# Two-layer stack: mixture-of-experts, bidirectional Mamba, gated feed-forward and causal attention

A Trainium2 kernel in Tile, and a series of changes to it. Each change is traced through the code, then its result is given.

The kernel keeps four sequences of 1,024 tokens in the constant tiles `self.x` and updates each in place through six stages: moe, mamba, moe, ffn, attention and ffn. Each stage is a generator that `run_all` exhausts before the next is traced. Each begins with `layernorm`, which writes a transposed high/low pair `xh` and `xl` in one slot each, so that `mm3` can form three-product matmuls on TensorE. Matmuls go to the PSUM tags `psA`, `psD` and `psM`. VectorE and ScalarE evacuate them into rotating SBUF tags such as `w`, `s8`, `t2` and `unit`, and DRAM tiles hold spilled weights, mamba partial sums and attention rows. The framework orders conflicting accesses to a tile by the order in which they are traced, and a tile takes its slot at its first write.

## The inputs

The reference program's inputs, by name, type and shape:

~~~text
L0_attn_hidden_states: float32 [4, 1024, 128]
L0_attn_in_proj_w: float32 [512, 128]
L0_attn_out_proj_w: float32 [128, 256]
L0_attn_conv_w_f: float32 [256, 4]
L0_attn_conv_b_f: float32 [256]
L0_attn_x_proj_w_f: float32 [40, 256]
L0_attn_dt_proj_w_f: float32 [256, 8]
L0_attn_dt_proj_b_f: float32 [256]
L0_attn_A_log_f: float32 [256, 16]
L0_attn_D_f: float32 [256]
L0_attn_conv_w_r: float32 [256, 4]
L0_attn_conv_b_r: float32 [256]
L0_attn_x_proj_w_r: float32 [40, 256]
L0_attn_dt_proj_w_r: float32 [256, 8]
L0_attn_dt_proj_b_r: float32 [256]
L0_attn_A_log_r: float32 [256, 16]
L0_attn_D_r: float32 [256]
L0_ffn_Wr1: float32 [128, 32]
L0_ffn_br1: float32 [32]
L0_ffn_Wr2: float32 [32, 8]
L0_ffn_br2: float32 [8]
L0_ffn_Ws1: float32 [128, 512]
L0_ffn_bs1: float32 [512]
L0_ffn_Ws2: float32 [512, 128]
L0_ffn_bs2: float32 [128]
L0_ffn_We1: float32 [8, 128, 512]
L0_ffn_be1: float32 [8, 512]
L0_ffn_We2: float32 [8, 512, 128]
L0_ffn_be2: float32 [8, 128]
L1_attn_w_in: float32 [384, 128]
L1_attn_b_in: float32 [384]
L1_attn_w_out: float32 [128, 128]
L1_attn_b_out: float32 [128]
L1_ffn_w1_w: float32 [512, 128]
L1_ffn_w1_s: float32 [512]
L1_ffn_w2_w: float32 [512, 128]
L1_ffn_w2_s: float32 [512]
L1_ffn_h1_w: float32 [512, 512]
L1_ffn_h1_s: float32 [512]
L1_ffn_h2_w: float32 [512, 512]
L1_ffn_h2_s: float32 [512]
L1_ffn_w3_w: float32 [128, 512]
L1_ffn_w3_s: float32 [128]
~~~

## The kernel

This version passes the check below.

~~~python
from contextlib import ExitStack
import concourse.bass as bass
import concourse.tile as tile
from concourse import mybir
from concourse.masks import make_identity
from concourse._compat import with_exitstack
F32 = mybir.dt.float32
F32R = mybir.dt.float32r
BF16 = mybir.dt.bfloat16
I32 = mybir.dt.int32
U32 = mybir.dt.uint32
AF = mybir.ActivationFunctionType
ALU = mybir.AluOpType
AX = mybir.AxisListType
PSUM = bass.MemoryType.PSUM
DRAM = bass.MemoryType.DRAM
P = 128
B, L, C = 4, 1024, 128
NTOK = B * L
TB = 512
NC = L // TB
TPB = TB // P
LT = L // P
EPS = 1e-5
NE, NI = 8, 512
NK = NI // P
NR = 32
NS, NCONV, RANK = 16, 4, 8
NDBL = RANK + 2 * NS
PADL = NCONV - 1
H2 = 2
NH, HD = 16, 8
HG = 4
NG = NH // HG
HS = 32
VW = HD + 1
ATT_SCALE = HD ** -0.5
MASKED = -3.0e38
NPART = 3
QROWS = HD * NPART * NPART
ROWS = 96
MROWS = ROWS + NPART
MV = NCONV + 1 + 1 + NS + 1
W_BUFS = 7
XN_BUFS = 1
S8_BUFS = 6
T2_BUFS = 8
MB_UNITS = 5
BURST = 1
DA_BUFS = 3
BC_BUFS = 4
def as_tiles(ap):
    return ap.rearrange("p (t c) -> p t c", c=C)
class Kernel:
    def __init__(self, ctx, tc, a, out):
        self.tc, self.nc, self.a = tc, tc.nc, a
        nc = self.nc
        self.out = out
        self.const = ctx.enter_context(tc.tile_pool(name="const", bufs=1))
        self.sb = ctx.enter_context(tc.tile_pool(name="sb", bufs=1))
        self.ps = ctx.enter_context(tc.tile_pool(name="ps", bufs=1, space=PSUM))
        self.dr = ctx.enter_context(tc.tile_pool(name="dr", bufs=1, space=DRAM))
        const = self.const
        xin = a["x"].rearrange("(b t p) c -> b p t c", p=P, b=B)
        self.x = []
        for b in range(B):
            t = const.tile([P, LT, C], F32, name=f"x{b}")
            nc.sync.dma_start(t, xin[b])
            self.x.append(t)
        self.ident = const.tile([P, P], F32, name="ident")
        make_identity(nc, self.ident)
        self.spilled = {}
        self.moe_consts()
    def load(self, name, shape, src=None, dtype=F32):
        t = self.const.tile(shape, dtype, name=name)
        self.nc.sync.dma_start(t, self.a[name] if src is None else src)
        return t
    def split(self, hi, lo, src):
        nc = self.nc
        nc.scalar.copy(hi, src)
        nc.vector.tensor_tensor(lo, src, hi.bitcast(F32), ALU.subtract)
    def const_split(self, name, shape, src):
        raw = self.work("w", shape, bufs=W_BUFS)
        self.nc.sync.dma_start(raw, src)
        hi = self.const.tile(shape, F32R, name=name + "_h")
        lo = self.const.tile(shape, F32R, name=name + "_l")
        self.split(hi, lo, raw)
        return hi, lo
    def work(self, tag, shape, dtype=F32, bufs=1):
        return self.sb.tile(shape, dtype, name=tag, tag=tag, bufs=bufs)
    def t2(self, shape, dtype=F32):
        return self.sb.tile(shape, dtype, name="t2", tag="t2", bufs=T2_BUFS)
    def s8(self, shape, dtype=F32):
        return self.sb.tile(shape, dtype, name="s8", tag="s8", bufs=S8_BUFS)
    def bank(self, tag, bufs):
        return self.ps.tile([P, TB], F32, name="ps" + tag, tag="ps" + tag, bufs=bufs)
    def psA(self):
        return self.bank("A", 4)
    def psD(self):
        return self.bank("D", 2)
    def psM(self):
        return self.bank("M", 2)
    def mm3(self, out, w, x, start=True, stop=True):
        mm = self.nc.tensor.matmul
        mm(out, w[1], x[0], start=start, stop=False)
        mm(out, w[0], x[1], start=False, stop=False)
        mm(out, w[0], x[0], start=False, stop=stop)
    def weights(self, key, src, shape=(P, NI)):
        nc, shape = self.nc, list(shape)
        hi = self.work("w", shape, F32R, bufs=W_BUFS)
        lo = self.work("w", shape, F32R, bufs=W_BUFS)
        if key not in self.spilled:
            raw = self.work("w", shape, bufs=W_BUFS)
            nc.sync.dma_start(raw, src)
            self.split(hi, lo, raw)
            d = self.dr.tile([2, *shape], F32, name="spill_" + key)
            nc.sync.dma_start(d[0], hi.bitcast(F32))
            nc.sync.dma_start(d[1], lo.bitcast(F32))
            self.spilled[key] = d
        else:
            d = self.spilled[key]
            nc.sync.dma_start(hi.bitcast(F32), d[0])
            nc.sync.dma_start(lo.bitcast(F32), d[1])
        return hi, lo
    def layernorm(self, b):
        nc, x = self.nc, self.x[b]
        mv = self.work("ln_mv", [P, LT, 2], bufs=2)
        for t in range(LT):
            st = self.work("ln_st", [P, 6], bufs=4)
            nc.vector.bn_stats(st, x[:, t, :])
            nc.vector.bn_aggr(mv[:, t, :], st)
        small = [P, LT]
        v = self.work("ln_v", small, bufs=2)
        nc.vector.tensor_scalar(v, mv[:, :, 1], EPS, None, ALU.add)
        half = self.work("ln_half", small, I32, bufs=2)
        nc.vector.tensor_scalar(half, v.bitcast(I32), 1, None, ALU.logical_shift_right)
        guess = self.work("ln_guess", small, I32, bufs=2)
        nc.vector.tensor_scalar(guess, half, -1.0, float(0x5F3759DF), ALU.mult, ALU.add)
        r = guess.bitcast(F32)
        for _ in range(3):
            q = self.work("ln_q", small, bufs=2)
            nc.vector.tensor_tensor(q, r, r, ALU.mult)
            nc.vector.tensor_tensor(q, q, v, ALU.mult)
            nc.vector.tensor_scalar(q, q, -0.5, 1.5, ALU.mult, ALU.add)
            r2 = self.work("ln_r", small, bufs=4)
            nc.vector.tensor_tensor(r2, r, q, ALU.mult)
            r = r2
        yield 1.0
        xh = self.work("xh", [P, L], F32R, bufs=XN_BUFS)
        xl = self.work("xl", [P, L], F32R, bufs=XN_BUFS)
        for c in range(NC):
            pt = self.psM()
            for i in range(TPB):
                t = c * TPB + i
                xn = self.work("ln_xn", [P, C], bufs=4)
                nc.vector.tensor_scalar(
                    xn, x[:, t, :], mv[:, t, 0:1], r[:, t : t + 1], ALU.subtract, ALU.mult
                )
                nc.tensor.transpose(pt[:, bass.ts(i, P)], xn, self.ident)
            self.split(xh[:, bass.ts(c, TB)], xl[:, bass.ts(c, TB)], pt)
            yield 1.0
        return xh, xl
    def rows(self, b, c):
        return self.x[b][:, c * TPB : (c + 1) * TPB, :]
    def moe_consts(self):
        nc, a, const = self.nc, self.a, self.const
        self.wr1 = self.const_split("wr1", [P, P], a["wr1"])
        self.wr2 = self.load("wr2", [NR + 1, NE])
        self.b1 = self.load("moe_cols", [P, (NE + 1) * NK + 1])
        self.b2 = self.load("moe_b2", [NE + 1, C])
        self.iota = const.tile([P, NE], F32, name="iota")
        for e in range(NE):
            nc.gpsimd.memset(self.iota[:, e : e + 1], float(e - NE))
    def gating(self, lg):
        nc = self.nc
        big = [P, LT, NE]
        def over_experts(s):
            return s.unsqueeze(2).to_broadcast(big)
        def tmp(name, shape=(P, LT)):
            return self.work("g_" + name, list(shape))
        io = self.iota.unsqueeze(1).to_broadcast(big)
        def first_max(src, m, oh):
            nc.vector.tensor_reduce(m, src, AX.X, ALU.max)
            nc.vector.tensor_tensor(oh, src, over_experts(m), ALU.is_equal)
            nc.vector.tensor_tensor(oh, oh, io, ALU.mult)
            at = tmp("at")
            nc.vector.tensor_reduce(at, oh, AX.X, ALU.min)
            nc.vector.tensor_tensor(oh, io, over_experts(at), ALU.is_equal)
        m1, m2 = tmp("m1"), tmp("m2")
        oh1, oh2 = tmp("oh1", big), tmp("oh2", big)
        first_max(lg, m1, oh1)
        rest = tmp("rest", big)
        nc.vector.scalar_tensor_tensor(rest, oh1, MASKED, lg, ALU.mult, ALU.add)
        first_max(rest, m2, oh2)
        ex = tmp("ex", [P, LT, NE + 1])
        nc.vector.tensor_tensor(ex[:, :, :NE], lg, over_experts(m1), ALU.subtract)
        nc.vector.tensor_tensor(ex[:, :, NE], m2, m1, ALU.subtract)
        nc.scalar.activation(ex, ex, AF.Exp)
        s, rs = tmp("s"), tmp("rs")
        nc.vector.tensor_reduce(s, ex[:, :, :NE], AX.X, ALU.add)
        nc.vector.reciprocal(rs, s)
        d = tmp("d")
        nc.vector.scalar_tensor_tensor(d, ex[:, :, NE], -1.0, rs, ALU.add, ALU.mult)
        nc.scalar.activation(d, d, AF.Exp, scale=0.5)
        den, w1, w2 = tmp("den"), tmp("w1"), tmp("w2")
        nc.vector.tensor_scalar(den, d, 1.0, None, ALU.add)
        nc.vector.reciprocal(w1, den)
        nc.vector.tensor_tensor(w2, d, w1, ALU.mult)
        wa = self.work("g_w", [P, LT, NE + 1], bufs=2)
        nc.gpsimd.memset(wa, 1.0)
        nc.vector.tensor_tensor(oh1, oh1, over_experts(w1), ALU.mult)
        nc.vector.tensor_tensor(oh2, oh2, over_experts(w2), ALU.mult)
        nc.vector.tensor_tensor(wa[:, :, 0:NE], oh1, oh2, ALU.add)
        return wa
    def moe(self, b):
        nc, a = self.nc, self.a
        xh, xl = yield from self.layernorm(b)
        lgp = self.psM()[:, : LT * NE].rearrange("p (t e) -> p t e", e=NE)
        for c in range(NC):
            at = bass.ts(c, TB)
            rp = self.psA()
            self.mm3(rp, self.wr1, (xh[:, at], xl[:, at]))
            rT = self.t2([NR + 1, TB])
            nc.gpsimd.memset(rT[NR : NR + 1, :], 1.0)
            nc.scalar.activation(rT[:NR], rp[:NR], AF.Relu, bias=self.b1[:NR, (NE + 1) * NK :])
            for i in range(TPB):
                nc.tensor.matmul(
                    lgp[:, c * TPB + i, :], rT[:, bass.ts(i, P)], self.wr2, start=True, stop=True
                )
            yield 2.0
        lg = self.work("lg", [P, LT, NE])
        nc.vector.tensor_copy(lg, lgp)
        wa = self.gating(lg)
        yield 0.5
        accs = [self.t2([P, TPB, C]) for _ in range(NC)]
        def up(e, c, w1):
            at = bass.ts(c, TB)
            h = self.s8([P, NK, TB])
            for k in range(NK):
                pu = self.psA()
                ks = bass.ts(k, P)
                self.mm3(pu, (w1[0][:, ks], w1[1][:, ks]), (xh[:, at], xl[:, at]))
                nc.scalar.activation(
                    h[:, k, :], pu, AF.Silu, bias=self.b1[:, e * NK + k : e * NK + k + 1]
                )
            return h
        def down(e, c, h, w2):
            acc, rows = accs[c], self.rows(b, c)
            shared = e == NE
            pd = self.psD()
            if shared:
                wp = self.psM()
                for i in range(TPB):
                    nc.tensor.transpose(wp[: NE + 1, bass.ts(i, P)], wa[:, c * TPB + i, :], self.ident)
                wT = self.t2([NE + 1, TB])
                nc.scalar.copy(wT, wp[: NE + 1])
            for i in range(TPB):
                at = bass.ts(i, P)
                for k in range(NK):
                    nc.tensor.matmul(
                        pd[:, at], h[:, k, at], w2[:, k, :],
                        start=(k == 0), stop=(k == NK - 1 and not shared),
                    )
                if shared:
                    nc.tensor.matmul(pd[:, at], wT[:, at], self.b2, start=False, stop=True)
            pd = as_tiles(pd)
            if shared:
                nc.vector.scalar_tensor_tensor(rows, acc, 0.5, rows, ALU.mult, ALU.add)
                nc.vector.scalar_tensor_tensor(rows, pd, 0.5, rows, ALU.mult, ALU.add)
                return
            gate = wa[:, c * TPB : (c + 1) * TPB, e : e + 1].to_broadcast([P, TPB, C])
            if e == 0:
                nc.vector.tensor_tensor(acc, pd, gate, ALU.mult)
                return
            ht = self.t2([P, TPB, C])
            nc.vector.tensor_tensor(ht, pd, gate, ALU.mult)
            nc.gpsimd.tensor_tensor(acc, acc, ht, ALU.add)
        pending = None
        for e in range(NE + 1):
            w1 = self.weights(f"moe{e}", a["ws1"] if e == NE else a["we1"][e])
            w2 = self.work("w", [P, NK, C], bufs=W_BUFS)
            src = a["ws2"] if e == NE else a["we2"][e]
            nc.sync.dma_start(w2, src.rearrange("(k p) c -> p k c", p=P))
            for c in range(NC):
                h = up(e, c, w1)
                yield 2.6
                if pending is not None:
                    down(*pending)
                    yield 3.5
                pending = (e, c, h, w2)
        down(*pending)
        yield 3.5
    def mamba_consts(self):
        nc, a, const = self.nc, self.a, self.const
        self.w_in = self.const_split("w_in", [P, 4 * P], a["in_projT"])
        self.w_out = self.load("w_out", [P, H2, C], a["out_projT"].rearrange("(h p) c -> p h c", p=P))
        self.w_x = self.load(
            "w_x", [P, 2, H2, NDBL], a["x_projT"].rearrange("d (h p) o -> p d h o", p=P)
        )
        self.w_dt = self.load("w_dt", [RANK, 2, H2 * P], a["dt_projT"].rearrange("d r o -> r d o"))
        self.vec = self.load("vec", [P, 2, H2, MV], a["mamba_cols"])
        self.A = const.tile([P, 2, H2, NS], F32, name="A")
        nc.scalar.activation(self.A, self.vec[:, :, :, NCONV + 2 : NCONV + 2 + NS], AF.Exp)
        nc.vector.tensor_scalar(self.A, self.A, -1.0, None, ALU.mult)
    def mamba(self, b):
        nc = self.nc
        xh, xl = yield from self.layernorm(b)
        def wide(tag, bufs):
            return self.work(tag, [P, L], bufs=bufs)
        def unit(n=L):
            return self.work("unit", [P, L + 2 * PADL], bufs=MB_UNITS)[:, :n]
        xp = []
        szd = self.dr.tile([H2, P, L], F32, name=f"sz{b}")
        for h in range(H2):
            t = unit(L + 2 * PADL)
            nc.gpsimd.memset(t[:, 0:PADL], 0.0)
            nc.gpsimd.memset(t[:, PADL + L :], 0.0)
            xp.append(t)
        for o in range(4):
            w = tuple(x[:, bass.ts(o, P)] for x in self.w_in)
            sz = None if o < H2 else unit()
            for c in range(NC):
                at = bass.ts(c, TB)
                p = self.psM()
                self.mm3(p, w, (xh[:, at], xl[:, at]))
                if o < H2:
                    nc.vector.tensor_copy(xp[o][:, PADL + c * TB : PADL + (c + 1) * TB], p)
                else:
                    nc.scalar.activation(sz[:, at], p, AF.Silu)
            if sz is not None:
                nc.sync.dma_start(szd[o - H2], sz)
            yield 1.5
        yd = self.dr.tile([H2, P, L], F32, name=f"yd{b}")
        ud = self.dr.tile([H2, P, L], F32, name=f"ud{b}")
        def convolve(d, h):
            v = self.vec[:, d, h]
            def tap(k):
                at = k if d == 0 else 2 * PADL - k
                return xp[h][:, at : at + L]
            u = wide("mb_u", 2) if d == 0 else unit()
            nc.gpsimd.tensor_scalar(u, tap(0), v[:, 0:1], v[:, NCONV : NCONV + 1], ALU.mult, ALU.add)
            for k in range(1, NCONV):
                nc.vector.scalar_tensor_tensor(u, tap(k), v[:, k : k + 1], u, ALU.mult, ALU.add)
            nc.scalar.activation(u, u, AF.Silu)
            skip = v[:, MV - 1 : MV]
            t = unit()
            nc.gpsimd.tensor_scalar(t, u, skip, 0.0, ALU.mult, ALU.add)
            if d == 0:
                nc.sync.dma_start(yd[h], t)
            else:
                nc.gpsimd.dma_start(out=yd[h], in_=t, accum_op=ALU.add)
                nc.sync.dma_start(ud[h], u)
            return u
        us0 = []
        for h in range(H2):
            us0.append(convolve(0, h))
            yield 3.6
            convolve(1, h)
            yield 3.6
        for d in range(2):
            flip = slice(None) if d == 0 else slice(None, None, -1)
            us = us0
            if d == 1:
                us = [wide("mb_u", 2) for h in range(H2)]
                for h in range(H2):
                    nc.sync.dma_start(us[h], ud[h])
            dbl = unit()[:NDBL]
            for c in range(NC):
                at = bass.ts(c, TB)
                p = self.psM()
                for h in range(H2):
                    nc.tensor.matmul(
                        p[:NDBL], self.w_x[:, d, h, :], us[h][:, at],
                        start=(h == 0), stop=(h == H2 - 1),
                    )
                nc.scalar.copy(dbl[:, at], p[:NDBL])
            bcd = self.dr.tile([NDBL, L], F32, name=f"bc{b}{d}")
            nc.sync.dma_start(bcd, dbl)
            yield 1.0
            dts = [wide(f"dt{h}", 1) for h in range(H2)]
            es = [unit() for h in range(H2)]
            for h in range(H2):
                bias = self.vec[:, d, h, NCONV + 1 : NCONV + 2]
                for c in range(NC):
                    at = bass.ts(c, TB)
                    p = self.psM()
                    nc.tensor.matmul(
                        p, self.w_dt[:, d, bass.ts(h, P)], dbl[:RANK, at], start=True, stop=True
                    )
                    nc.scalar.activation(es[h][:, at], p, AF.Abs, bias=bias)
                    nc.vector.tensor_scalar(dts[h][:, at], p, bias, 0.0, ALU.add, ALU.max)
            for h in range(H2):
                nc.scalar.activation(es[h], es[h], AF.Exp, scale=-1.0)
            yield 2.0
            ws = []
            for h in range(H2):
                w = unit()
                nc.gpsimd.tensor_scalar(w, es[h], 1.0, 1.0, ALU.mult, ALU.add)
                nc.vector.scalar_tensor_tensor(es[h], w, -1.0, es[h], ALU.add, ALU.subtract)
                ws.append(w)
            for h in range(H2):
                nc.scalar.activation(ws[h], ws[h], AF.Ln)
                nc.gpsimd.tensor_tensor(dts[h], dts[h], ws[h], ALU.add)
                nc.gpsimd.tensor_tensor(dts[h], dts[h], es[h], ALU.subtract)
                nc.gpsimd.tensor_tensor(us[h], dts[h], us[h], ALU.mult)
            yield 2.4
            def decays(n0):
                t = self.work("dA", [P, BURST, H2, L], bufs=DA_BUFS)
                for i in range(BURST):
                    for h in range(H2):
                        n = n0 + i
                        nc.scalar.activation(
                            t[:, i, h], dts[h], AF.Exp, scale=self.A[:, d, h, n : n + 1]
                        )
                return t
            ahead = decays(0)
            for n in range(NS):
                if n % BURST == 0:
                    dA = ahead
                    if n + BURST < NS:
                        ahead = decays(n + BURST)
                bc = []
                for row in (RANK + n, RANK + NS + n):
                    t = wide("bc", BC_BUFS)
                    nc.sync.dma_start(t, bcd[row, :].partition_broadcast(P))
                    bc.append(t)
                for h in range(H2):
                    w = unit()
                    nc.vector.tensor_tensor(w, us[h], bc[0], ALU.mult)
                    nc.vector.tensor_tensor_scan(
                        w[:, flip], dA[:, n % BURST, h, flip], w[:, flip], 0.0, ALU.mult, ALU.add
                    )
                    nc.vector.tensor_tensor(w, w, bc[1], ALU.mult)
                    nc.gpsimd.dma_start(out=yd[h], in_=w, accum_op=ALU.add)
                    yield 3.4
        ys = []
        for h in range(H2):
            sz, y = unit(), unit()
            nc.sync.dma_start(sz, szd[h])
            nc.sync.dma_start(y, yd[h])
            nc.vector.tensor_tensor(y, y, sz, ALU.mult)
            ys.append(y)
        for c in range(NC):
            po = self.psM()
            for i in range(TPB):
                at = bass.ts(c * TPB + i, P)
                for h in range(H2):
                    nc.tensor.matmul(
                        po[:, bass.ts(i, P)], ys[h][:, at], self.w_out[:, h, :],
                        start=(h == 0), stop=(h == H2 - 1),
                    )
            rows = self.rows(b, c)
            nc.vector.tensor_tensor(rows, as_tiles(po), rows, ALU.add)
            yield 2.0
    def ffn_consts(self):
        nc, a = self.nc, self.a
        self.cols = self.load("ffn_cols", [P, 4 * NK])
        self.s3 = self.load("s3", [P, C], a["ffn_s3"].partition_broadcast(P))
        nc.vector.tensor_scalar(self.s3, self.s3, 0.5, None, ALU.mult)
    def fscale(self, which, o):
        return self.cols[:, which * NK + o : which * NK + o + 1]
    def ffn(self, b, last=False):
        nc, a = self.nc, self.a
        xh, xl = yield from self.layernorm(b)
        def s8(dtype):
            return self.s8([P, NK, TB], dtype)
        for c in range(NC):
            at = bass.ts(c, TB)
            hh, hl = s8(F32R), s8(F32R)
            w1, w2 = self.weights("f1", a["w1T"]), self.weights("f2", a["w2T"])
            for o in range(NK):
                p1, p2 = self.psA(), self.psA()
                for p, w in ((p1, w1), (p2, w2)):
                    self.mm3(p, tuple(x[:, bass.ts(o, P)] for x in w), (xh[:, at], xl[:, at]))
                g = self.t2([P, TB])
                nc.scalar.activation(g, p1, AF.Silu, scale=self.fscale(0, o))
                f = self.t2([P, TB])
                nc.vector.scalar_tensor_tensor(f, p2, self.fscale(1, o), g, ALU.mult, ALU.mult)
                self.split(hh[:, o, :], hl[:, o, :], f)
                yield 1.3
            for which in (2, 3):
                if which == 2:
                    nh, nl = s8(F32R), s8(F32R)
                else:
                    nh = s8(F32)
                for o in range(NK):
                    p = self.psA()
                    src = a[f"h{which - 1}T"][:, bass.ts(o, P)].rearrange("(k p) n -> p k n", p=P)
                    w = self.weights(f"h{which}{o}", src, (P, NK, P))
                    for k in range(NK):
                        self.mm3(
                            p, (w[0][:, k, :], w[1][:, k, :]), (hh[:, k, :], hl[:, k, :]),
                            start=(k == 0), stop=(k == NK - 1),
                        )
                    if which == 2:
                        f = self.t2([P, TB])
                        nc.scalar.activation(f, p, AF.Gelu, scale=self.fscale(which, o))
                        self.split(nh[:, o, :], nl[:, o, :], f)
                    else:
                        nc.scalar.activation(nh[:, o, :], p, AF.Gelu, scale=self.fscale(which, o))
                    yield 2.6
                hh, hl = nh, nl
            w3 = self.work("w", [P, NK, C], bufs=W_BUFS)
            nc.sync.dma_start(w3, a["w3T"].rearrange("(k p) n -> p k n", p=P))
            po = self.psD()
            for i in range(TPB):
                for k in range(NK):
                    nc.tensor.matmul(
                        po[:, bass.ts(i, P)], hh[:, k, bass.ts(i, P)], w3[:, k, :],
                        start=(k == 0), stop=(k == NK - 1),
                    )
            t = self.t2([P, TPB, C])
            rows = self.rows(b, c)
            nc.vector.tensor_tensor(
                t, as_tiles(po), self.s3.unsqueeze(1).to_broadcast([P, TPB, C]), ALU.mult
            )
            nc.gpsimd.tensor_tensor(rows, rows, t, ALU.add)
            if last:
                o = self.out.rearrange("(b c t p) d -> b c p t d", p=P, b=B, c=NC)
                nc.sync.dma_start(o[b, c], rows)
            yield 3.5
    def attention_consts(self):
        nc, a, const = self.nc, self.a, self.const
        self.wq = self.const_split("wq", [P, P], a["wqT"])
        self.wk = self.const_split("wk", [P, P], a["wkT"])
        self.wv = self.const_split("wv", [P, P], a["wvT"])
        self.wo = self.load("wo", [P, C], a["woT"])
        self.qk_cols = self.load("qk_cols", [P, 2])
        self.bv = self.load("bv", [P, C], a["bv_row"].partition_broadcast(P))
        self.bo = self.load("bo", [P, C], a["bo_row"].partition_broadcast(P))
        self.identb = const.tile([P, P], BF16, name="identb")
        nc.vector.tensor_copy(self.identb, self.ident)
        m = self.t2([P, P])
        nc.gpsimd.memset(m, 0.0)
        nc.gpsimd.affine_select(
            out=m, in_=m, compare_op=ALU.is_ge, fill=MASKED, base=0,
            pattern=[[-1, P]], channel_multiplier=1,
        )
        self.maskb = const.tile([P, P], BF16, name="maskb")
        nc.vector.tensor_copy(self.maskb, m)
    def parts(self, dst, src):
        nc = self.nc
        nc.vector.tensor_copy(dst[0], src)
        nc.vector.tensor_tensor(src, src, dst[0], ALU.subtract)
        nc.vector.tensor_copy(dst[1], src)
        nc.vector.tensor_tensor(dst[2], src, dst[1], ALU.subtract)
    def attention(self, b):
        nc = self.nc
        xh, xl = yield from self.layernorm(b)
        shape = [P, NPART, NPART, L]
        qd = self.dr.tile(shape, BF16, name=f"qd{b}")
        kd = self.dr.tile(shape, BF16, name=f"kd{b}")
        md = self.dr.tile([NG, NPART * HG * LT, P], BF16, name=f"md{b}")
        for is_q, w, d in ((True, self.wq, qd), (False, self.wk, kd)):
            for c in range(NC):
                at = bass.ts(c, TB)
                p = self.psA()
                self.mm3(p, w, (xh[:, at], xl[:, at]))
                f = self.t2([P, TB])
                if is_q:
                    nc.vector.tensor_scalar(f, p, self.qk_cols[:, 0:1], ATT_SCALE, ALU.add, ALU.mult)
                else:
                    nc.scalar.activation(f, p, AF.Identity, bias=self.qk_cols[:, 1:2])
                part = self.work("part", [P, NPART, TB], BF16, bufs=2)
                self.parts([part[:, i, :] for i in range(NPART)], f)
                for i in range(NPART):
                    dst = d[:, i, :, at] if is_q else d[:, :, i, at]
                    nc.sync.dma_start(dst, part[:, i : i + 1, :].to_broadcast([P, NPART, TB]))
                yield 1.0
        v = self.s8([P, LT, NH * VW + HS - VW])
        nc.gpsimd.memset(v, 1.0)
        vh = v[:, :, : NH * VW].rearrange("p t (h w) -> p t h w", w=VW)[:, :, :, :HD]
        for c in range(NC):
            p = self.psA()
            for i in range(TPB):
                at = bass.ts(c * TPB + i, P)
                o = p[:, bass.ts(i, P)]
                nc.tensor.matmul(o, xl[:, at], self.wv[0], start=True, stop=False)
                nc.tensor.matmul(o, xh[:, at], self.wv[1], start=False, stop=False)
                nc.tensor.matmul(o, xh[:, at], self.wv[0], start=False, stop=True)
            shape = [P, TPB, NH, HD]
            nc.vector.tensor_tensor(
                vh[:, c * TPB : (c + 1) * TPB],
                p.rearrange("p (t h d) -> p t h d", h=NH, d=HD),
                self.bv.rearrange("p (h d) -> p h d", d=HD).unsqueeze(1).to_broadcast(shape), ALU.add,
            )
            yield 2.6
        o = self.s8([P, LT, NH, HD])
        qrows = qd.rearrange("(g h d) i j t -> g (d i j) h t", g=NG, h=HG)
        krows = kd.rearrange("(g h d) i j t -> g (d i j) h t", g=NG, h=HG)
        stacks = []
        for i in range(2):
            qs, ks = self.s8([P, HG, L], BF16), self.s8([P, HG, L], BF16)
            for t in (qs, ks):
                nc.gpsimd.memset(t[64:ROWS], 0.0)
            nc.gpsimd.memset(ks[ROWS:MROWS], 1.0)
            stacks.append((qs, ks))
        def fetch(g):
            qs, ks = stacks[g % 2]
            nc.sync.dma_start(qs[:QROWS], qrows[g])
            nc.sync.dma_start(ks[:QROWS], krows[g])
            return qs, ks
        def maxima(g, qs, ks):
            nm = self.work("nm", [P, HG, LT, NC], bufs=2)
            for j in range(HG):
                for qt in range(LT):
                    for c in range(qt // TPB + 1):
                        diag = c == qt // TPB
                        width = (qt % TPB + 1) * P if diag else TB
                        sc = self.psA()
                        nc.tensor.matmul(
                            sc[:, :width], qs[:ROWS, j, bass.ts(qt, P)],
                            ks[:ROWS, j, c * TB : c * TB + width], start=True, stop=not diag,
                        )
                        if diag:
                            nc.tensor.matmul(
                                sc[:, width - P : width], self.identb, self.maskb,
                                start=False, stop=True,
                            )
                        nc.vector.tensor_reduce(
                            nm[:, j, qt, c : c + 1], sc[:, :width], AX.X, ALU.max, negate=True
                        )
                    yield 0.6
            nc.vector.tensor_tensor(
                nm[:, :, TPB:, 0], nm[:, :, TPB:, 0], nm[:, :, TPB:, 1], ALU.min
            )
            nmp = self.work("nmp", [P, NPART, HG, LT], BF16, bufs=2)
            self.parts([nmp[:, i] for i in range(NPART)], nm[:, :, :, 0])
            p = self.psA()
            n = NPART * HG * LT
            nc.tensor.matmul(
                p[:n, :P], nmp.rearrange("p i j t -> p (i j t)"), self.identb, start=True, stop=True
            )
            mx = self.work("mx", [n, P], BF16, bufs=2)
            nc.scalar.copy(mx, p[:n, :P])
            nc.sync.dma_start(md[g], mx)
            nc.sync.dma_start(
                qs[ROWS:MROWS], md[g].rearrange("(i r) q -> i (r q)", i=NPART).rearrange(
                    "i (j t) -> i j t", j=HG
                ),
            )
            yield 0.5
        def weigh(g, qs, ks):
            for c in range(NC):
                pav = self.psD()
                last = (c + 1) * TPB - 1
                for kt in range(last + 1):
                    q0 = max(0, kt * P - c * TB)
                    es = []
                    for j in range(HG):
                        e = self.work("w", [P, TB], bufs=W_BUFS)
                        es.append(e)
                        sc = self.psA()
                        nc.tensor.matmul(
                            sc[:, q0:], ks[:MROWS, j, bass.ts(kt, P)],
                            qs[:MROWS, j, c * TB + q0 : (c + 1) * TB], start=True, stop=True,
                        )
                        nc.scalar.activation(e[:, q0:], sc[:, q0:], AF.Exp)
                        if kt >= c * TPB:
                            tri = e[:, q0 : q0 + P]
                            nc.gpsimd.affine_select(
                                out=tri, in_=tri, compare_op=ALU.is_ge, fill=0.0, base=0,
                                pattern=[[1, P]], channel_multiplier=-1,
                            )
                    for j in range(HG):
                        at = (g * HG + j) * VW
                        nc.tensor.matmul(
                            pav[j * HS : (j + 1) * HS, q0:], v[:, kt, at : at + HS], es[j][:, q0:],
                            start=(kt == 0), stop=(kt == last),
                        )
                    yield 2.0
                av = self.t2([P, TB])
                nc.vector.tensor_copy(av, pav)
                pt = self.psM()
                for i in range(TPB):
                    nc.tensor.transpose(pt[:, bass.ts(i, P)], av[:, bass.ts(i, P)], self.ident)
                pt = pt.rearrange("p (t h s) -> p t h s", h=HG, s=HS)
                rs = self.work("rs", [P, TPB, HG, 1], bufs=2)
                nc.vector.reciprocal(rs, pt[:, :, :, HD : HD + 1])
                nc.vector.tensor_tensor(
                    o[:, c * TPB : (c + 1) * TPB, g * HG : (g + 1) * HG, :],
                    pt[:, :, :, :HD], rs.to_broadcast([P, TPB, HG, HD]), ALU.mult,
                )
                yield 0.5
        cur = fetch(0)
        yield from maxima(0, *cur)
        for g in range(NG):
            nxt = fetch(g + 1) if g + 1 < NG else None
            streams = [weigh(g, *cur)]
            if nxt is not None:
                streams.append(maxima(g + 1, *nxt))
            yield from interleave(streams)
            cur = nxt
        for c in range(NC):
            pt = self.psM()
            for i in range(TPB):
                nc.tensor.transpose(
                    pt[:, bass.ts(i, P)],
                    o[:, c * TPB + i].rearrange("p h d -> p (h d)"), self.ident,
                )
            oT = self.t2([P, TB])
            nc.vector.tensor_copy(oT, pt)
            po = self.psD()
            for i in range(TPB):
                nc.tensor.matmul(
                    po[:, bass.ts(i, P)], oT[:, bass.ts(i, P)], self.wo, start=True, stop=True
                )
            y = self.t2([P, TPB, C])
            nc.vector.tensor_tensor(
                y, as_tiles(po), self.bo.unsqueeze(1).to_broadcast([P, TPB, C]), ALU.add
            )
            number = self.t2([P, TPB, C], U32)
            nc.vector.tensor_tensor(number, y, y, ALU.is_equal)
            rows = self.rows(b, c)
            nc.vector.tensor_tensor(y, y, rows, ALU.add)
            nc.vector.copy_predicated(rows, number, y)
            yield 2.0
def interleave(streams):
    clocks = [0.0] * len(streams)
    live = list(range(len(streams)))
    while live:
        i = min(live, key=lambda n: clocks[n])
        try:
            cost = next(streams[i])
            clocks[i] += cost
            yield cost
        except StopIteration:
            live.remove(i)
def run_all(gen):
    for _ in gen:
        pass
@with_exitstack
def kernel_body(ctx: ExitStack, tc: tile.TileContext, a: dict, out: bass.AP):
    k = Kernel(ctx, tc, a, out)
    k.mamba_consts()
    k.ffn_consts()
    k.attention_consts()
    plan(k)
def plan(k):
    for b in range(B):
        for stage in (k.moe, k.mamba, k.moe, k.ffn, k.attention):
            run_all(stage(b))
        run_all(k.ffn(b, last=True))
def _layout(np, i):
    i = {k: np.asarray(v) for k, v in i.items()}
    m, f, g = "L0_attn_", "L0_ffn_", "L1_ffn_"
    def cols(v):
        return v.reshape(-1, P).T
    br1 = np.zeros((P, 1), np.float32)
    br1[:NR, 0] = i[f + "br1"]
    a = {
        "x": i[m + "hidden_states"].reshape(NTOK, C),
        "wr1": np.pad(i[f + "Wr1"], ((0, 0), (0, P - NR))),
        "wr2": np.concatenate([i[f + "Wr2"], i[f + "br2"][None]]),
        "moe_cols": np.concatenate([cols(i[f + "be1"]), cols(i[f + "bs1"]), br1], 1),
        "moe_b2": np.concatenate([i[f + "be2"], i[f + "bs2"][None]]),
        "ws1": i[f + "Ws1"],
        "ws2": i[f + "Ws2"],
        "we1": i[f + "We1"],
        "we2": i[f + "We2"],
        "in_projT": i[m + "in_proj_w"].T,
        "out_projT": i[m + "out_proj_w"].T,
        "x_projT": np.stack([i[m + "x_proj_w_" + d].T for d in "fr"]),
        "dt_projT": np.stack([i[m + "dt_proj_w_" + d].T for d in "fr"]),
    }
    packed = [
        np.concatenate(
            [
                i[m + "conv_w_" + d],
                i[m + "conv_b_" + d][:, None],
                i[m + "dt_proj_b_" + d][:, None],
                i[m + "A_log_" + d],
                i[m + "D_" + d][:, None],
            ],
            1,
        )
        for d in "fr"
    ]
    a["mamba_cols"] = np.stack(packed).reshape(2, 2, P, MV).transpose(2, 0, 1, 3)
    a["ffn_cols"] = np.concatenate([cols(i[g + n]) for n in ("w1_s", "w2_s", "h1_s", "h2_s")], 1)
    a["ffn_s3"] = i[g + "w3_s"]
    for n in ("w1", "w2", "h1", "h2", "w3"):
        a[n + "T"] = i[g + n + "_w"].T
    wq, wk, wv = np.split(i["L1_attn_w_in"], 3)
    bq, bk, bv = np.split(i["L1_attn_b_in"], 3)
    a["wqT"], a["wkT"], a["wvT"] = wq.T, wk.T, wv.T
    a["qk_cols"] = np.stack([bq, bk], 1)
    a["bv_row"] = bv
    a["woT"] = i["L1_attn_w_out"].T
    a["bo_row"] = i["L1_attn_b_out"]
    return {k: np.ascontiguousarray(v) for k, v in a.items()}
def kernel(**inputs):
    import numpy as _np
    import concourse.bacc as _bacc
    import concourse.tile as _tile
    from concourse import mybir as _mybir
    from concourse.bass_utils import run_bass_kernel_spmd as _run
    nc = _bacc.Bacc("TRN2", target_bir_lowering=False, num_devices=1)
    arrays, args = {}, {}
    for name, a in _layout(_np, inputs).items():
        arrays[f"in_{name}_dram"] = a
        args[name] = nc.dram_tensor(
            f"in_{name}_dram", a.shape, _mybir.dt.from_np(a.dtype), kind="ExternalInput"
        ).ap()
    out = nc.dram_tensor("out_0_dram", (NTOK, C), F32, kind="ExternalOutput").ap()
    with _tile.TileContext(nc) as tc:
        kernel_body(tc, args, out)
    r = _run(nc, [arrays], core_ids=[0])
    return r.results[0]["out_0_dram"].reshape(B, L, C)
~~~

## The check

Each version is built for the chip and then run in the instruction-level simulator with its race detector on. The run must end, and the outputs must be finite and agree with the reference within bounds. A version can fail by a data race (a PSUM bank conflict among them), a semaphore race, a deadlock, NaN or inf, wrong values, a read of memory that it has not written, or a refusal by the build. The simulator fills memory that was never written with NaN and refuses most reads of bytes that still belong to an earlier tile. Tile gives a tile its slot at its first write; tiles of one tag take their slots in the order in which the code first writes them, while other ready work may be reordered; a deadlock over slots is found when the kernel is built.

## Change 1, to the kernel above

~~~diff
--- before.py
+++ after.py
@@ -44,11 +44,20 @@
 W_BUFS = 7
 XN_BUFS = 1
 S8_BUFS = 6
-T2_BUFS = 8
+T2_BUFS = 7
 MB_UNITS = 5
 BURST = 1
 DA_BUFS = 3
 BC_BUFS = 4
+STREAMS = (
+    tuple(("mb", b) for b in range(B)),
+    (
+        ("m1", 0), ("m1", 1), ("m1", 2), ("m2", 0), ("f1", 0), ("m1", 3), ("at", 0), ("f2", 0),
+        ("m2", 1), ("f1", 1), ("at", 1), ("f2", 1), ("m2", 2), ("f1", 2), ("at", 2), ("f2", 2),
+        ("m2", 3), ("f1", 3), ("at", 3), ("f2", 3),
+    ),
+)
+PACES = (1.5, 1.0)
 def as_tiles(ap):
     return ap.rearrange("p (t c) -> p t c", c=C)
 class Kernel:
@@ -737,10 +746,37 @@
     k.attention_consts()
     plan(k)
 def plan(k):
-    for b in range(B):
-        for stage in (k.moe, k.mamba, k.moe, k.ffn, k.attention):
-            run_all(stage(b))
-        run_all(k.ffn(b, last=True))
+    done = set()
+    def stream(stages, pace):
+        for kind, b in stages:
+            after = {"mb": "m1", "m2": "mb", "f1": "m2", "at": "f1", "f2": "at"}.get(kind)
+            while after is not None and (after, b) not in done:
+                yield None
+            gen = {
+                "m1": k.moe, "mb": k.mamba, "m2": k.moe, "f1": k.ffn, "at": k.attention,
+                "f2": lambda b: k.ffn(b, last=True),
+            }[kind](b)
+            for cost in gen:
+                yield cost * pace
+            done.add((kind, b))
+    streams = [stream(s, pace) for s, pace in zip(STREAMS, PACES)]
+    clocks = [0.0] * len(streams)
+    live = set(range(len(streams)))
+    waiting = {}
+    while live:
+        for i in sorted(live, key=lambda n: clocks[n]):
+            cost = next(streams[i], -1)
+            if cost == -1:
+                live.remove(i)
+                break
+            if cost is not None:
+                clocks[i] += cost
+                for n in live:
+                    if waiting.get(n):
+                        clocks[n] = max(clocks[n], clocks[i])
+                waiting[i] = False
+                break
+            waiting[i] = True
 def _layout(np, i):
     i = {k: np.asarray(v) for k, v in i.items()}
     m, f, g = "L0_attn_", "L0_ffn_", "L1_ffn_"
~~~

The change replaces the sequential loop in `plan` with two cost-paced streams, one of mamba stages and one of all others, and sets `T2_BUFS` to 7. Two things are to be checked: whether slot waits on the shared `xh`, `xl` and `psM` tiles never form a cycle between the streams, and whether the `done` gating traces every stage on `x[b]` in its required order.

`layernorm` puts two `pt` tiles into the two `psM` slots, and each frees its slot once split into the single `xh` and `xl`. A cycle needs both slots held by one stream's `pt` while the owner of `xh` needs `psM` to finish reading it. Mamba's first segment for batch 0 falls beside `("m1", 1)`. From that common clock t, moe's `pt` tiles come at t and t+1, mamba's first at t+1.5, `lgp` at t+2 and mamba's second at t+3. So `lgp` keeps a slot, and `up` reads `xh` through `psA` alone; `wp` comes after the last `up`. Mamba of batches 1 and 2 has nothing beside it: the second stream waits at `("m2", 0)` with its clock drawn level, and on a tie `sorted` puts the mamba stream first. Mamba of batch 3 begins beside `("at", 0)`, whose projections use `psA`. The other layernorms traced during a mamba stage come in its scan, after its in-projection. No cycle forms.

`done.add((kind, b))` runs only once `for cost in gen` is exhausted. `after` puts mb behind m1, m2 behind mb, then f1, at and f2, so every stage on `x[b]` is traced in order. `("m2", 0)` waits on mb 0, which needs only m1 0, and mb 3 waits on m1 3, so both streams never wait together.

Verdict: it passes the check.

Result: the version passed the check.

## Change 2, to the kernel above

~~~diff
--- before.py
+++ after.py
@@ -669,7 +669,7 @@
                             start=(kt == 0), stop=(kt == last),
                         )
                     yield 2.0
-                av = self.t2([P, TB])
+                av = self.work("av", [P, TB], bufs=1)
                 nc.vector.tensor_copy(av, pav)
                 pt = self.psM()
                 for i in range(TPB):
@@ -698,18 +698,18 @@
                     pt[:, bass.ts(i, P)],
                     o[:, c * TPB + i].rearrange("p h d -> p (h d)"), self.ident,
                 )
-            oT = self.t2([P, TB])
+            oT = self.work("av", [P, TB], bufs=1)
             nc.vector.tensor_copy(oT, pt)
             po = self.psD()
             for i in range(TPB):
                 nc.tensor.matmul(
                     po[:, bass.ts(i, P)], oT[:, bass.ts(i, P)], self.wo, start=True, stop=True
                 )
-            y = self.t2([P, TPB, C])
+            y = self.work("ht", [P, TPB, C], bufs=2)
             nc.vector.tensor_tensor(
                 y, as_tiles(po), self.bo.unsqueeze(1).to_broadcast([P, TPB, C]), ALU.add
             )
-            number = self.t2([P, TPB, C], U32)
+            number = self.work("number", [P, TPB, C], U32)
             nc.vector.tensor_tensor(number, y, y, ALU.is_equal)
             rows = self.rows(b, c)
             nc.vector.tensor_tensor(y, y, rows, ALU.add)
~~~

The change moves attention's `av` and `oT` to a one-buffer tag `av`, `y` to a two-buffer tag `ht`, and `number` to its own tag, leaving `T2_BUFS` at 8. Two things are to be checked: whether the single `av` slot is free at each new first write, and whether the added tags fit in each SBUF partition beside all other tiles.

`av` is first written by `nc.vector.tensor_copy(av, pav)` and read only by the four transposes into `pt`. Its eight uses, four groups by two `c`, come from one `weigh` generator after another. Each new copy waits for four transposes, which need only `pt` and `self.ident`. `oT` follows the last group, and four matmuls into `po` read it. The single slot is free at every first write.

Tags `av` (one slot), `ht` (two) and `number` (one) hold 512 four-byte elements per slot, so they add 8 KiB per partition. `T2_BUFS = 8` stays, so `t2` still takes 16 KiB. With `s8` at 48, `dA` 24, `unit` 20.2, `bc` 16, `w` 14, then `mb_u`, `dt0` with `dt1`, and `xh` with `xl` at 8 each, `part` 6 and 6.2 of small tags, pool `sb` held 174.4 KiB. It now asks for 182.4.

Pool `const` takes 32.1 KiB, 16 of it `self.x`. The Trainium skill's SBUF page leaves about 208 KiB of a partition after the DMA scratch. The two pools need 214.5 KiB, so `sb` cannot be placed.

Verdict: the build refuses it.

Result: the version was refused by the build.

~~~text
ValueError: Not enough space for pool "sb" with 182.40625 kb per partition, max_allocated=0 in MemoryType.SB. There was 175.78125 kb per partition left
  Pool allocated at kernel.py:60
  line 807, in kernel: kernel_body(tc, args, out)
~~~

## Change 3, to the kernel above

~~~diff
--- before.py
+++ after.py
@@ -43,7 +43,7 @@
 MV = NCONV + 1 + 1 + NS + 1
 W_BUFS = 7
 XN_BUFS = 1
-S8_BUFS = 6
+S8_BUFS = 4
 T2_BUFS = 8
 MB_UNITS = 5
 BURST = 1
~~~

The change lowers `S8_BUFS` from 6 to 4, so every tile of tag `s8` in moe, ffn and attention shares four slots. Two things are to be checked: whether four slots cover the `hh`, `hl`, `nh` and `nl` tiles live together in `ffn`, and whether they cover `v`, `o` and the `qs` and `ks` stacks live together in `attention`.

In `ffn`, the matmuls of `which == 2` read `hh` and `hl` while `split` fills `nh` and `nl`: four tiles. At `which == 3` the first pair is finished, and one new `nh` joins the two still read. Four slots cover `ffn`.

In `attention`, `nc.gpsimd.memset(v, 1.0)` takes the first slot. `o` takes none yet, since its first write is in `weigh`. The stack loop then memsets `qs` and `ks` for `i` = 0, and `qs` for `i` = 1, which makes four. The memset of the second `ks` is the fifth request and must wait.

None of the four holders can leave. The second `qs` is read only together with the second `ks`. `v` is read by `weigh(1)` and `weigh(3)`, which also read that `ks`. The first pair is needed until `weigh(2)`, whose `psA` tiles `sc` are first written behind those of `maxima(1)`; their matmul reads the second `ks`. Each release therefore waits on the memset, and the memset waits on a release. `o` would be a sixth live tile besides.

Verdict: it deadlocks.

Result: the version deadlocked.

~~~text
DeadlockException: Deadlock detected!
Tile g_w_12523 (needed by I-12524, InstMemset from kernel.py::210) is waiting for a slot of tag 'g_w' (without tag= or offset=, a tile's tag is its name) of pool 'sb' (bufs=2); all of that tag's slots are held by g_w_6458, g_w_8258.
Tile s8_3760 (needed by I-3762, InstMemset from kernel.py::595) is waiting for a slot of tag 's8' (without tag= or offset=, a tile's tag is its name) of pool 'sb' (bufs=4); all of that tag's slots are held by s8_3723, s8_3754, s8_3755, s8_3759.
If the tiles on a line above must be live at the same time, raise bufs= for their tag or give some of them another tag.
  line 806, in kernel: with _tile.TileContext(nc) as tc:
~~~

## Change 4, to the kernel above

~~~diff
--- before.py
+++ after.py
@@ -472,28 +472,29 @@
                 p1, p2 = self.psA(), self.psA()
                 for p, w in ((p1, w1), (p2, w2)):
                     self.mm3(p, tuple(x[:, bass.ts(o, P)] for x in w), (xh[:, at], xl[:, at]))
-                g = self.t2([P, TB])
+                g = self.work("ffn_g", [P, TB], bufs=2)
                 nc.scalar.activation(g, p1, AF.Silu, scale=self.fscale(0, o))
-                f = self.t2([P, TB])
+                f = self.work("ffn_f", [P, TB], bufs=2)
                 nc.vector.scalar_tensor_tensor(f, p2, self.fscale(1, o), g, ALU.mult, ALU.mult)
                 self.split(hh[:, o, :], hl[:, o, :], f)
                 yield 1.3
             for which in (2, 3):
+                ws = [
+                    self.weights(f"h{which}{k}", a[f"h{which - 1}T"][bass.ts(k, P), :]) for k in range(NK)
+                ]
                 if which == 2:
                     nh, nl = s8(F32R), s8(F32R)
                 else:
                     nh = s8(F32)
                 for o in range(NK):
                     p = self.psA()
-                    src = a[f"h{which - 1}T"][:, bass.ts(o, P)].rearrange("(k p) n -> p k n", p=P)
-                    w = self.weights(f"h{which}{o}", src, (P, NK, P))
                     for k in range(NK):
                         self.mm3(
-                            p, (w[0][:, k, :], w[1][:, k, :]), (hh[:, k, :], hl[:, k, :]),
+                            p, tuple(x[:, bass.ts(o, P)] for x in ws[k]), (hh[:, k, :], hl[:, k, :]),
                             start=(k == 0), stop=(k == NK - 1),
                         )
                     if which == 2:
-                        f = self.t2([P, TB])
+                        f = self.work("ffn_f", [P, TB], bufs=2)
                         nc.scalar.activation(f, p, AF.Gelu, scale=self.fscale(which, o))
                         self.split(nh[:, o, :], nl[:, o, :], f)
                     else:
@@ -509,7 +510,7 @@
                         po[:, bass.ts(i, P)], hh[:, k, bass.ts(i, P)], w3[:, k, :],
                         start=(k == 0), stop=(k == NK - 1),
                     )
-            t = self.t2([P, TPB, C])
+            t = self.work("ht", [P, TPB, C], bufs=2)
             rows = self.rows(b, c)
             nc.vector.tensor_tensor(
                 t, as_tiles(po), self.s3.unsqueeze(1).to_broadcast([P, TPB, C]), ALU.mult
@@ -530,7 +531,7 @@
         self.bo = self.load("bo", [P, C], a["bo_row"].partition_broadcast(P))
         self.identb = const.tile([P, P], BF16, name="identb")
         nc.vector.tensor_copy(self.identb, self.ident)
-        m = self.t2([P, P])
+        m = self.work("wraw", [P, P], bufs=2)
         nc.gpsimd.memset(m, 0.0)
         nc.gpsimd.affine_select(
             out=m, in_=m, compare_op=ALU.is_ge, fill=MASKED, base=0,
~~~

The change loads each hidden layer's `ffn` weights as four row blocks in `ws` before the `o` loop, and moves `g`, `f`, `t` and the mask tile `m` off `t2` to other tags. Two things are to be checked: whether the seven `w` slots cover everything `ws` keeps live plus `raw`, and whether the added tags fit in each SBUF partition.

`ws` holds the pairs of four `weights` calls, and every `o` reads all four `k` blocks, so four `hi` and four `lo` tiles stay live through the `o` loop. On the first pass each call also needs a `raw`. With three pairs and the fourth `raw` held, all `W_BUFS = 7` slots are taken, and that `raw` is freed only after copying into the fourth `hi`, which has no slot. Seven slots do not cover `ws`.

That shortage is met only when slots are granted, on leaving `with _tile.TileContext(nc) as tc:`. The pools are opened and closed inside that block by `kernel_body`, so their size decides first.

`ffn_g`, `ffn_f` and `ht` take two slots of 2 KiB each, 12 KiB, and `wraw` two of 512 bytes, 1 KiB. `t2` keeps its eight slots. The printed tags of `sb` sum to 174.4 KiB, 48 of them `s8` and 24 `dA`, so the pool asks for 187.4. `const` takes 32.1 KiB, and a partition offers about 208 KiB after the DMA scratch. 219.5 KiB does not fit, and `sb` is refused.

Verdict: the build refuses it.

Result: the version was refused by the build.

~~~text
ValueError: Not enough space for pool "sb" with 187.40625 kb per partition, max_allocated=0 in MemoryType.SB. There was 175.78125 kb per partition left
  Pool allocated at kernel.py:60
  line 808, in kernel: kernel_body(tc, args, out)
~~~

## Change 5, to the kernel above

~~~diff
--- before.py
+++ after.py
@@ -43,12 +43,13 @@
 MV = NCONV + 1 + 1 + NS + 1
 W_BUFS = 7
 XN_BUFS = 1
-S8_BUFS = 6
+S8_BUFS = 4
 T2_BUFS = 8
 MB_UNITS = 5
 BURST = 1
 DA_BUFS = 3
 BC_BUFS = 4
+STACKS = 1
 def as_tiles(ap):
     return ap.rearrange("p (t c) -> p t c", c=C)
 class Kernel:
@@ -538,6 +539,15 @@
         )
         self.maskb = const.tile([P, P], BF16, name="maskb")
         nc.vector.tensor_copy(self.maskb, m)
+        self.stacks = []
+        for i in range(STACKS):
+            q = const.tile([P, HG, L], BF16, name=f"qs{i}")
+            k = const.tile([P, HG, L], BF16, name=f"ks{i}")
+            for t in (q, k):
+                nc.gpsimd.memset(t[64:ROWS], 0.0)
+            nc.gpsimd.memset(k[ROWS:MROWS], 1.0)
+            self.stacks.append((q, k))
+        self.nstack = 0
     def parts(self, dst, src):
         nc = self.nc
         nc.vector.tensor_copy(dst[0], src)
@@ -588,15 +598,9 @@
         o = self.s8([P, LT, NH, HD])
         qrows = qd.rearrange("(g h d) i j t -> g (d i j) h t", g=NG, h=HG)
         krows = kd.rearrange("(g h d) i j t -> g (d i j) h t", g=NG, h=HG)
-        stacks = []
-        for i in range(2):
-            qs, ks = self.s8([P, HG, L], BF16), self.s8([P, HG, L], BF16)
-            for t in (qs, ks):
-                nc.gpsimd.memset(t[64:ROWS], 0.0)
-            nc.gpsimd.memset(ks[ROWS:MROWS], 1.0)
-            stacks.append((qs, ks))
         def fetch(g):
-            qs, ks = stacks[g % 2]
+            qs, ks = self.stacks[self.nstack % STACKS]
+            self.nstack += 1
             nc.sync.dma_start(qs[:QROWS], qrows[g])
             nc.sync.dma_start(ks[:QROWS], krows[g])
             return qs, ks
@@ -646,26 +650,24 @@
                 last = (c + 1) * TPB - 1
                 for kt in range(last + 1):
                     q0 = max(0, kt * P - c * TB)
-                    es = []
+                    e = self.s8([P, HG, TB])
                     for j in range(HG):
-                        e = self.work("w", [P, TB], bufs=W_BUFS)
-                        es.append(e)
                         sc = self.psA()
                         nc.tensor.matmul(
                             sc[:, q0:], ks[:MROWS, j, bass.ts(kt, P)],
                             qs[:MROWS, j, c * TB + q0 : (c + 1) * TB], start=True, stop=True,
                         )
-                        nc.scalar.activation(e[:, q0:], sc[:, q0:], AF.Exp)
-                        if kt >= c * TPB:
-                            tri = e[:, q0 : q0 + P]
-                            nc.gpsimd.affine_select(
-                                out=tri, in_=tri, compare_op=ALU.is_ge, fill=0.0, base=0,
-                                pattern=[[1, P]], channel_multiplier=-1,
-                            )
+                        nc.scalar.activation(e[:, j, q0:], sc[:, q0:], AF.Exp)
+                    if kt >= c * TPB:
+                        tri = e[:, :, q0 : q0 + P]
+                        nc.gpsimd.affine_select(
+                            out=tri, in_=tri, compare_op=ALU.is_ge, fill=0.0, base=0,
+                            pattern=[[0, HG], [1, P]], channel_multiplier=-1,
+                        )
                     for j in range(HG):
                         at = (g * HG + j) * VW
                         nc.tensor.matmul(
-                            pav[j * HS : (j + 1) * HS, q0:], v[:, kt, at : at + HS], es[j][:, q0:],
+                            pav[j * HS : (j + 1) * HS, q0:], v[:, kt, at : at + HS], e[:, j, q0:],
                             start=(kt == 0), stop=(kt == last),
                         )
                     yield 2.0
~~~

The change makes the `qs`/`ks` stacks constants with `STACKS = 1`, lowers `S8_BUFS` to 4, and gathers each key tile's four exponentials in one `s8` tile. Two things are to be checked: whether `weigh(g)` reads group `g`'s rows although `fetch(g + 1)` is traced first, and whether four `s8` slots cover `v`, `o` and the `e` tiles.

`fetch` is a plain function, so its two DMAs are traced when it is called. `nxt = fetch(g + 1) if g + 1 < NG else None` stands before `streams = [weigh(g, *cur)]` is run. With `STACKS = 1`, `self.stacks[self.nstack % STACKS]` is the same pair on every call, so `cur` and `nxt` name the same two tiles.

The framework orders accesses to a tile as they are traced. `fetch(1)` therefore overwrites `qs[:QROWS]` and `ks[:QROWS]` after `maxima(0)` has read them, and every score matmul of `weigh(0)` reads group 1's rows. The value slice still uses `at = (g * HG + j) * VW`, so group 0's values are weighted with exponentials of group 1's scores. Only `weigh(3)`, with no later fetch, reads its own rows: heads 0 to 11 are wrong. All these accesses are ordered, so no race arises, and the ones column of `v` still normalises the sums.

`v` and `o` hold at most two `s8` slots. Each `e` is read by four matmuls and released without needing another `s8` tile, so four slots suffice. The output is finite and wrong.

Verdict: it gives wrong values.

Result: the version gave wrong values.

~~~text
output 0 (4, 1024, 128): relative error 2.975e-01 (under 2e-2 is asked for); farthest at (0, 582, 87): -2.658592700958252 for 0.45622265338897705
~~~

## Change 6, on top of change 1

~~~diff
--- before.py
+++ after.py
@@ -44,7 +44,7 @@
 W_BUFS = 7
 XN_BUFS = 1
 S8_BUFS = 6
-T2_BUFS = 7
+T2_BUFS = 8
 MB_UNITS = 5
 BURST = 1
 DA_BUFS = 3
~~~

The change raises `T2_BUFS` from 7 to 8 in the version whose `plan` interleaves two streams, and alters nothing else. Two things are to be checked: whether the eighth `t2` slot fits in each SBUF partition beside all other tags and constants, and whether slot waits over `t2`, `xh`, `xl` and `psM` still resolve in the interleaved order.

Pool `sb` with eight `t2` slots of 2 KiB holds `t2` 16 KiB, `s8` 48, `dA` 24, `unit` 20.2, `bc` 16, `w` 14, and 8 each for `mb_u`, for `dt0` with `dt1`, and for `xh` with `xl`. `part` adds 6 and the small tags 6.2, which gives 174.4 KiB. `const` takes 32.1 KiB, 16 of it `self.x`. The total of 206.5 KiB is below the 208 KiB that remain after the DMA scratch, so the eighth slot fits.

After setup, only moe, ffn and attention take `t2`, all in the second stream and one stage at a time; mamba takes none. The trace order comes from the yielded costs, not from slot counts. Where mamba of batch 0 starts beside `("m1", 1)`, `psM` is asked for by moe's two `pt`, mamba's first `pt`, `lgp`, then mamba's second `pt`, so `lgp` has a slot while mamba waits for `xh`. Moe's `up` then finishes through `psA` and frees `xh`. Where mamba of batch 3 starts beside `("at", 0)`, the readers of `xh` use only `psA`. Mamba of batches 1 and 2 is traced while the second stream waits at `("m2", 0)`. Every wait resolves.

Verdict: it passes the check.

Result: the version passed the check.

## Change 7, to the kernel above

~~~diff
--- before.py
+++ after.py
@@ -405,7 +405,7 @@
                 nc.gpsimd.tensor_tensor(us[h], dts[h], us[h], ALU.mult)
             yield 2.4
             def decays(n0):
-                t = self.work("dA", [P, BURST, H2, L], bufs=DA_BUFS)
+                t = self.work("dA", [P, BURST, H2, L], bufs=2)
                 for i in range(BURST):
                     for h in range(H2):
                         n = n0 + i
@@ -421,7 +421,7 @@
                         ahead = decays(n + BURST)
                 bc = []
                 for row in (RANK + n, RANK + NS + n):
-                    t = wide("bc", BC_BUFS)
+                    t = wide("bc", 4)
                     nc.sync.dma_start(t, bcd[row, :].partition_broadcast(P))
                     bc.append(t)
                 for h in range(H2):
@@ -433,20 +433,17 @@
                     nc.vector.tensor_tensor(w, w, bc[1], ALU.mult)
                     nc.gpsimd.dma_start(out=yd[h], in_=w, accum_op=ALU.add)
                     yield 3.4
-        ys = []
         for h in range(H2):
-            sz, y = unit(), unit()
+            sz = unit()
             nc.sync.dma_start(sz, szd[h])
-            nc.sync.dma_start(y, yd[h])
-            nc.vector.tensor_tensor(y, y, sz, ALU.mult)
-            ys.append(y)
+            nc.vector.tensor_tensor(yd[h], yd[h], sz, ALU.mult)
         for c in range(NC):
             po = self.psM()
             for i in range(TPB):
                 at = bass.ts(c * TPB + i, P)
                 for h in range(H2):
                     nc.tensor.matmul(
-                        po[:, bass.ts(i, P)], ys[h][:, at], self.w_out[:, h, :],
+                        po[:, bass.ts(i, P)], yd[h][:, at], self.w_out[:, h, :],
                         start=(h == 0), stop=(h == H2 - 1),
                     )
             rows = self.rows(b, c)
@@ -463,7 +460,7 @@
         nc, a = self.nc, self.a
         xh, xl = yield from self.layernorm(b)
         def s8(dtype):
-            return self.s8([P, NK, TB], dtype)
+            return self.work("s8", [P, NK, TB], dtype, bufs=S8_BUFS)
         for c in range(NC):
             at = bass.ts(c, TB)
             hh, hl = s8(F32R), s8(F32R)
~~~

The change gives `dA` two buffers, writes the `bc` count as a literal 4, allocates ffn's `s8` tiles through `work`, and uses `yd[h]` directly in mamba's final multiply and projection. Two things are to be checked: whether two `dA` slots cover both `dA` and `ahead`, and whether `yd` lies in memory that `nc.vector.tensor_tensor` and `nc.tensor.matmul` can access.

`ahead = decays(0)` fills one `dA` tile. At each `n`, `dA = ahead` keeps it and, except at the last, `decays(n + BURST)` fills the next, so two tiles are in use. The request at `n` + 1 needs the slot of step `n`, whose readers are the two `tensor_tensor_scan` calls traced before it. They depend on `us`, `bc` and `unit` tiles, not on a later `dA`. Two slots are enough. The literal 4 equals `BC_BUFS`, and `self.work("s8", ..., bufs=S8_BUFS)` asks for the same tag and count as `self.s8`.

`yd` is made by `self.dr.tile([H2, P, L], F32, name=f"yd{b}")`, and `self.dr` is opened with `space=DRAM`. Until now only DMAs have touched it, the accumulating ones included. The Trainium skill's SBUF page gives VectorE and TensorE lanes into SBUF and leaves HBM to the AXI fabric, over which DMA engines move data.

`nc.vector.tensor_tensor(yd[h], yd[h], sz, ALU.mult)` names DRAM as output and as first input, so the instruction cannot be built. The matmul that reads `yd[h][:, at]` breaks the same rule, but it is traced later, so the multiply is met first.

Verdict: the build refuses it.

Result: the version was refused by the build.

~~~text
AssertionError: assertion failed: matches!(ap.space(py)?, MemoryType::SB | MemoryType::PSUM)
  line 735, in kernel_body: plan(k)
  line 739, in plan: run_all(stage(b))
  line 727, in run_all: for _ in gen:
  line 439, in mamba: nc.vector.tensor_tensor(yd[h], yd[h], sz, ALU.mult)
~~~

## Change 8, to the kernel above

~~~diff
--- before.py
+++ after.py
@@ -272,7 +272,7 @@
             if e == 0:
                 nc.vector.tensor_tensor(acc, pd, gate, ALU.mult)
                 return
-            ht = self.t2([P, TPB, C])
+            ht = self.work("ht", [P, TPB, C], bufs=2)
             nc.vector.tensor_tensor(ht, pd, gate, ALU.mult)
             nc.gpsimd.tensor_tensor(acc, acc, ht, ALU.add)
         pending = None
@@ -307,12 +307,12 @@
         xh, xl = yield from self.layernorm(b)
         def wide(tag, bufs):
             return self.work(tag, [P, L], bufs=bufs)
-        def unit(n=L):
-            return self.work("unit", [P, L + 2 * PADL], bufs=MB_UNITS)[:, :n]
+        def unit():
+            return wide("mb_u4", MB_UNITS)
         xp = []
         szd = self.dr.tile([H2, P, L], F32, name=f"sz{b}")
         for h in range(H2):
-            t = unit(L + 2 * PADL)
+            t = self.work(f"xp{h}", [P, L + 2 * PADL])
             nc.gpsimd.memset(t[:, 0:PADL], 0.0)
             nc.gpsimd.memset(t[:, PADL + L :], 0.0)
             xp.append(t)
@@ -330,41 +330,30 @@
             if sz is not None:
                 nc.sync.dma_start(szd[o - H2], sz)
             yield 1.5
-        yd = self.dr.tile([H2, P, L], F32, name=f"yd{b}")
-        ud = self.dr.tile([H2, P, L], F32, name=f"ud{b}")
-        def convolve(d, h):
-            v = self.vec[:, d, h]
-            def tap(k):
-                at = k if d == 0 else 2 * PADL - k
-                return xp[h][:, at : at + L]
-            u = wide("mb_u", 2) if d == 0 else unit()
-            nc.gpsimd.tensor_scalar(u, tap(0), v[:, 0:1], v[:, NCONV : NCONV + 1], ALU.mult, ALU.add)
-            for k in range(1, NCONV):
-                nc.vector.scalar_tensor_tensor(u, tap(k), v[:, k : k + 1], u, ALU.mult, ALU.add)
-            nc.scalar.activation(u, u, AF.Silu)
-            skip = v[:, MV - 1 : MV]
-            t = unit()
-            nc.gpsimd.tensor_scalar(t, u, skip, 0.0, ALU.mult, ALU.add)
-            if d == 0:
-                nc.sync.dma_start(yd[h], t)
-            else:
-                nc.gpsimd.dma_start(out=yd[h], in_=t, accum_op=ALU.add)
-                nc.sync.dma_start(ud[h], u)
-            return u
-        us0 = []
-        for h in range(H2):
-            us0.append(convolve(0, h))
-            yield 3.6
-            convolve(1, h)
-            yield 3.6
+        yd = [wide(f"yd{h}", 1) for h in range(H2)]
         for d in range(2):
             flip = slice(None) if d == 0 else slice(None, None, -1)
-            us = us0
-            if d == 1:
-                us = [wide("mb_u", 2) for h in range(H2)]
-                for h in range(H2):
-                    nc.sync.dma_start(us[h], ud[h])
-            dbl = unit()[:NDBL]
+            us = []
+            for h in range(H2):
+                v = self.vec[:, d, h]
+                def tap(k):
+                    at = k if d == 0 else 2 * PADL - k
+                    return xp[h][:, at : at + L]
+                u = wide("mb_u", 2)
+                nc.gpsimd.tensor_scalar(
+                    u, tap(0), v[:, 0:1], v[:, NCONV : NCONV + 1], ALU.mult, ALU.add
+                )
+                for k in range(1, NCONV):
+                    nc.vector.scalar_tensor_tensor(u, tap(k), v[:, k : k + 1], u, ALU.mult, ALU.add)
+                nc.scalar.activation(u, u, AF.Silu)
+                us.append(u)
+                skip = v[:, MV - 1 : MV]
+                t = yd[h] if d == 0 else unit()
+                nc.gpsimd.tensor_scalar(t, u, skip, 0.0, ALU.mult, ALU.add)
+                if d == 1:
+                    nc.gpsimd.dma_start(out=yd[h], in_=t, accum_op=ALU.add)
+                yield 3.6
+            dbl = self.work("dbl", [NDBL, L])
             for c in range(NC):
                 at = bass.ts(c, TB)
                 p = self.psM()
~~~

The change keeps mamba's `yd` in SBUF, gives `xp0`, `xp1`, `dbl` and `ht` their own tags, renames `unit`'s tag to `mb_u4`, and convolves each direction inside the `d` loop. Two things are to be checked: whether the accumulating DMAs into `yd[h]` are ordered against its other accesses, and whether the enlarged set of tiles fits in each SBUF partition.

`yd[h]` is first written at `d` = 0 by `nc.gpsimd.tensor_scalar(t, u, skip, 0.0, ALU.mult, ALU.add)`, with `t` bound to `yd[h]`. Sixteen accumulating DMAs follow, then at `d` = 1 one more with the skip term and another sixteen, and last the copy into `y`. All of them name the same tile, so the framework's tracking puts each behind the completion of the one before. The accumulations are ordered.

The printed tags of `sb` take 174.4 KiB: `s8` 48, `dA` 24, `unit` 20.2, `t2` and `bc` 16 each, `w` 14 and the rest 36.2. `mb_u4` keeps five slots, now of 4,096 bytes in place of 4,128. New are `ht` with 4 KiB, `yd0` and `yd1` with 8, `dbl` with 4, since its 1,024 floats per row are reserved on every partition, and `xp0` and `xp1` with 8. That is about 23.9 KiB more, 198.3 in all.

`const` takes 32.1 KiB. The Trainium skill's SBUF page leaves about 208 KiB per partition, and 230.4 KiB is asked for, so pool `sb` cannot be placed.

Verdict: the build refuses it.

Result: the version was refused by the build.

~~~text
ValueError: Not enough space for pool "sb" with 198.3125 kb per partition, max_allocated=0 in MemoryType.SB. There was 175.78125 kb per partition left
  Pool allocated at kernel.py:60
  line 796, in kernel: kernel_body(tc, args, out)
~~~
